# A change to a kernel

A Trainium2 kernel in raw Bass. Each change is traced through the code before it is run; then its result is given, and at the end why.

## The inputs

From the reference program:

~~~python
kernel_name = 'mk_seq_postln_d1_jaxref_r2_6e38d6'
~~~

The reference program's inputs, by name, type and shape:

~~~text
L0_attn_hidden_states: float32 [2, 4096, 512]
L0_attn_in_proj_w: float32 [2048, 512]
L0_attn_conv_w: float32 [1024, 1, 4]
L0_attn_conv_b: float32 [1024]
L0_attn_x_proj_w: float32 [96, 1024]
L0_attn_dt_proj_w: float32 [1024, 64]
L0_attn_dt_proj_b: float32 [1024]
L0_attn_A_log: float32 [1024, 16]
L0_attn_D: float32 [1024]
L0_attn_out_proj_w: float32 [512, 1024]
L0_ffn_W1: float32 [2048, 512]
L0_ffn_b1: float32 [2048]
L0_ffn_W2: float32 [512, 2048]
L0_ffn_b2: float32 [512]
~~~

## The kernel

This version passes the check below. Parts that the changes do not touch are left out, as marked.

~~~python
from contextlib import ExitStack
import concourse.bass as bass
from concourse import mybir
F32 = mybir.dt.float32
F32R = mybir.dt.float32r
ALU = mybir.AluOpType
ACT = mybir.ActivationFunctionType
AX = mybir.AxisListType
P = 128
BATCH, SEQ, DM = 2, 4096, 512
DI, NS, KC, DTR = 1024, 16, 4, 64
DFF = 2048
TC = 512
CHUNKS = BATCH * SEQ // TC
CPB = SEQ // TC
NB = DI // P
KM = DM // P
TB = TC // P
XD = DTR + 2 * NS
NJ = DFF // P
EPS_LN = 1e-5
EPS_Q = 1e-5
class Chunk:
    def __init__(self, i, j, bases=None):
        self.i, self.j, self.par, self.bases = i, j, j % 2, bases
    def count(self, per_chunk, count):
        base = self.bases[per_chunk] if self.bases else self.i * (2 * per_chunk)
        return base + (self.j * per_chunk + count)
    def token(self):
        return self.i * TC + (self.par * SEQ + self.j // 2 * TC)
    def near(self, d):
        return Chunk(self.i, self.j + d, self.bases)
def wait(eng, sem, chunk, per_chunk, count):
    value = chunk.count(per_chunk, count)
    if not isinstance(value, int) or value > 0:
        eng.wait_ge(sem, value)
def walk(eng, body):
    body(Chunk(0, 0), True, False)
    with eng.Fori(0, CHUNKS // 2 - 1) as i:
        bases = {n: eng.snap(i * (2 * n)) for n in COUNTS}
        for j in (1, 2):
            body(Chunk(i, j, bases), False, False)
# ... lines 43 to 49 stand in the diff
BB_RING = 4
def h_user_before(u):
# ... lines 52 to 57 left out
def pe_slots():
# ... lines 59 to 63 left out
        for i, at in ((1, (68, 69, 70, 71)), (2, (72, 73, 74, 75)), (3, (76, 77, 86, 87)), (4, (100, 101, 102, 103)),
                      (5, (104, 105, 106, 107)), (6, (108, 109, 110, 111)), (7, (112, 113, 114, 115))):
            slots[at[n]] = [("z", i, (n,))]
    for n in range(NB):
        for tb in range(TB):
            slots[4 + NB * tb + n] = [("o", tb, (n,))]
        slots[78 + n] = [("xd", 0, (n,))]
        slots[92 + n] = [("dt", n, ())]
# ... lines 72 to 103 stand in the diff
        for kind, i, _ in SLOTS[at]:
            if (kind, i) not in order:
# ... lines 106 to 116 stand in the diff
        wout = sb("wout", [P, NB, DM])
        wxp = sb("wxp", [P, NB, XD])
        wdt = sb("wdt", [DTR, DI])
        ident = sb("ident", [P, P])
# ... lines 121 to 125 left out
        ones = sb("ones_pair", [P, 2])
        epsln = sb("epsln", [P, 1])
        xt = sb("xt", [P, 2, KM, TC])
# ... lines 129 to 136 left out
        dtx = sb("dtx", [P, NB, TC])
        ya = sb("ya", [P, TB, 2 * P])
        ch = sb("ch", [P, 2, TB, 2 * P])
        bb = sb("bb", [P, BB_RING, TC])
        dbu = sb("dbu", [P, 2, 2, TC])
        h = sb("h", [P, 3, 2, TC])
        soft = sb("soft", [P, 2, 2, TC])
        rounded = sb("rounded", [P, 2, 2, TC])
        carry = sb("carry", [P, 2, NS, NB])
        ct = sb("ct", [P, 2, TB, NS])
        stats = sb("stats", [P, TB, 6])
        mv = sb("mv", [P, TB, 2])
        lnv = sb("lnv", [P, TB])
# ... lines 150 to 161 stand in the diff
        xt_in = sem("xt_in")
        x_in = sem("x_in")
# ... lines 164 to 166 left out
        consts_set = sem("consts_set")
        ident_zero = sem("ident_zero")
        ident_set = sem("ident_set")
# ... lines 170 to 187 left out
        dt_ready = sem("dt_ready")
        dtx_ready = sem("dtx_ready")
        decay_ready = sem("decay_ready")
        dbu_ready = sem("dbu_ready")
        scanned = sem("scanned")
        carried = sem("carried")
        ht_full = sem("ht_full")
        ch_ready = sem("ch_ready")
# ... lines 196 to 198 left out
        y_read = sem("y_read")
        gated = sem("gated")
        stats_ready = sem("stats_ready")
        stats_seen = sem("stats_seen")
        mv_ready = sem("mv_ready")
        lnv_ready = sem("lnv_ready")
# ... lines 205 to 210 stand in the diff
        N_SUMS = len(BY_ACT)
        N_YA = TB * len(BY_DVE)
        TAPS = NB * (KC - 1)
        def wait_full(eng, kind, chunk, i):
            wait(eng, full[kind], chunk, KINDS[kind], i + 1)
# ... lines 216 to 221 stand in the diff
                sp.dma_start(xt[:, f.par, :, :], x_cm.rearrange("(k p) t -> p k t", p=P)[:, :, bass.ds(token, TC)])\
                    .then_inc(xt_in, 16)
            def load_win(kind, i):
                block_of = i + (NB if kind == "z" else 0)
                slot = (i + 1) % 2 if kind == "x" else i % 2
                sp.dma_start(win[:, slot, :, :], w_in[block_of]).then_inc(win_in[kind][i % 2], 16)
# ... lines 228 to 232 left out
            def store_b(f):
                wait_read(sp, "xd", f, 0)
                sp.dma_start(b_rows[f.par, :, :], xdbl[DTR:DTR + NS, :]).then_inc(b_out, 16)
# ... lines 236 to 238 left out
                    .then_inc(x1_out, 16)
            def load_x(p, token):
# ... lines 241 to 246 stand in the diff
            load_win("x", 1)
            sp.dma_start(cw[:, :, :], conv_w).then_inc(weights_in, 16)
            for dst, src in ((cb, conv_b), (bdt, b_dt), (dsk, d_skip)):
                sp.dma_start(dst[:, :], src).then_inc(weights_in, 16)
            sp.dma_start(aneg[:, :, :], a_log).then_inc(alog_in, 16)
# ... lines 252 to 258 left out
            def chunk(c, is_first, is_last):
# ... lines 260 to 262 left out
                for u in range(UNITS):
# ... lines 264 to 284 left out
                    for i, at in ((1, 38), (2, 40), (3, 42), (4, 44), (5, 50), (6, 58), (7, 60)):
                        if u == at:
# ... lines 287 to 290 left out
                            elif i == 2:
                                wait_full(sp, "z", c, 0)
# ... lines 293 to 305 stand in the diff
            nc.gpsimd.memset(epsln[:, :], EPS_LN).then_inc(consts_set, 1)
            nc.gpsimd.memset(ident[:, :], 0.0).then_inc(ident_zero, 1)
            pool.wait_ge(consts_set, 2)
            pool.wait_ge(ident_zero, 1)
            nc.gpsimd.affine_select(out=ident[:, :], in_=ident[:, :], compare_op=ALU.not_equal, fill=1.0,
                                    base=0, pattern=[[-1, P]], channel_multiplier=1).then_inc(ident_set, 1)
            def gate(p, i):
                if i % 2 == 0:
                    wait(pool, z_ready, p, NP, i // 2 + 1)
                wait(pool, y_read, p, NB, i + 1)
                nc.gpsimd.tensor_tensor(x[:, p.par, i, :], x[:, p.par, i, :], z[:, i, :], ALU.mult).then_inc(gated, 1)
# ... lines 317 to 358 left out
            def chunk(c, is_first, is_last):
                p, f = c.near(-1), c.near(1)
                for u in range(UNITS):
# ... lines 362 to 366 left out
                    wait(pool, bb_in[u % BB_RING], c, UNITS // BB_RING * 16, (u // BB_RING + 1) * 16)
                    if n == 0:
                        wait(pool, dtx_ready, c, NB, 2 * q + 2)
                    wait(pool, scanned, c, SCANS, 2 * (u - 1))
# ... lines 371 to 376 stand in the diff
                        add_corr(f)
                    if u in EXCESS_AT:
# ... lines 379 to 387 left out
                    for i in GATE_AT.get(u, ()):
                        if i < NB - 2:
                            gate(c, i)
                        elif not is_first:
# ... lines 392 to 398 stand in the diff
            nc.scalar.activation(aneg[:, :, :], aneg[:, :, :], ACT.Exp).then_inc(a_exp, 1)
            act.wait_ge(weights_in, 16 * N_WEIGHTS)
            act.wait_ge(consts_set, 2)
# ... lines 402 to 464 left out
            def norm_ln(p):
                wait(act, mv_ready, p, 1, 1)
                nc.scalar.activation(lnv[:, :], mv[:, :, 1], ACT.Ln, bias=epsln[:, :]).then_inc(lnv_ready, 1)
            def norm_exp(p):
                wait(act, lnv_ready, p, 1, 1)
                nc.scalar.activation(rstd[:, :], lnv[:, :], ACT.Exp, scale=-0.5).then_inc(rstd_ready, 1)
            def norm_apply(p, tb):
                wait(act, shift_ready, p, 1, 1)
                nc.scalar.activation(xres[:, tb, :], xres[:, tb, :], ACT.Identity, bias=shift[:, tb:tb + 1],
                                     scale=rstd[:, tb:tb + 1]).then_inc(x1_ready, 1)
# ... lines 475 to 488 left out
            def chunk(c, is_first, is_last):
                p, f = c.near(-1), c.near(1)
                for u in range(UNITS):
                    for k in range(2):
# ... lines 493 to 528 left out
                        if not is_first:
                            for tb in NORM_AT.get(at, ()):
                                norm_apply(p, tb)
# ... lines 532 to 544 stand in the diff
            nc.vector.tensor_scalar(aneg[:, :, :], aneg[:, :, :], -1.0, None, ALU.mult).then_inc(a_set, 1)
            nc.vector.memset(hist[:, :, :, :], 0.0).then_inc(state_zero, 1)
# ... lines 547 to 568 left out
            def softplus_lift(f, q):
                wait(dve, e_ready, f, NP, q + 1)
                nc.vector.scalar_tensor_tensor(dt[:, f.par, pair(q), :], dt[:, f.par, pair(q), :], 0.0,
                                               soft[:, q % 2, :, :], ALU.max, ALU.add).then_inc(lifted, 1)
            def softplus_sum(f, q):
                wait(dve, excess_ready, f, NP, q + 1)
                nc.vector.scalar_tensor_tensor(dt[:, f.par, pair(q), :], soft[:, q % 2, :, :], 0.0,
                                               dt[:, f.par, pair(q), :], ALU.min, ALU.add).then_inc(dt_ready, 1)
# ... lines 577 to 588 stand in the diff
                a = BY_DVE.index(u)
                n = u % NS
# ... lines 591 to 609 left out
            def residual(p, tb):
                if tb == 0:
                    wait(dve, x_in, p, 16, 16)
                wait_full(dve, "o", p, tb)
                nc.vector.tensor_tensor(xres[:, tb, :], G[BANK["o", tb]][:, :], xres[:, tb, :], ALU.add)\
                    .then_inc(read["o"], 1)
            def norm_stats(p, tb):
                wait_read(dve, "o", p, tb)
                nc.vector.bn_stats(stats[:, tb, :], xres[:, tb, :]).then_inc(stats_ready, 1)
            def norm_sums(p):
                wait(dve, stats_ready, p, TB, TB)
                dve.sem_inc(stats_seen, 1)
                for tb in range(TB):
                    ins = nc.vector.bn_aggr(mv[:, tb, :], stats[:, tb, :])
                ins.then_inc(mv_ready, 1)
            def norm_shift(p):
# ... lines 626 to 631 stand in the diff
                    conv_tap(first, i, back)
                conv_save(first, i)
# ... lines 634 to 638 left out
            def chunk(c, is_first, is_last):
                p, f = c.near(-1), c.near(1)
                def between(at):
# ... lines 642 to 668 left out
                    if not is_first:
                        if at in RESIDUAL_AT:
                            residual(p, RESIDUAL_AT[at])
                        for tb in STATS_AT.get(at, ()):
                            norm_stats(p, tb)
                        if at == NORM_SUMS_AT:
# ... lines 675 to 680 stand in the diff
                    between(3 * u + 1)
# ... lines 682 to 695 stand in the diff
            def in_proj(kind, chunk, i, parts, room):
                slot = (i + 1) % 2 if kind == "x" else i % 2
# ... lines 698 to 702 left out
                for k in parts:
                    ins = nc.tensor.matmul(G[BANK[kind, i]][:, :], win[:, slot, k, :], xt[:, chunk.par, k, :],
# ... lines 705 to 727 left out
            def out_proj(p, tb, parts, room):
                if 0 in parts:
                    room("o", p, tb)
                for i in parts:
                    if tb == 0:
                        wait(pe, gated, p, NB, i + 1)
                    ins = nc.tensor.matmul(G[BANK["o", tb]][:, :], x[:, p.par, i, tb * P:(tb + 1) * P], wout[:, i, :],
                                           start=(i == 0), stop=(i == NB - 1))
                if NB - 1 in parts:
                    ins.then_inc(full["o"], 1)
# ... lines 738 to 771 left out
            def rooms(held):
                def room(kind, chunk, i):
                    bank = BANK[kind, i]
                    if held[bank]:
                        wait_read(pe, held[bank][0], held[bank][1], held[bank][2])
                    held[bank] = (kind, chunk, i)
                return room
            def last_z(p):
                held = [None, None]
                for i in (NB - 2, NB - 1):
                    held[BANK["z", i]] = ("z", p, i)
                return held
# ... lines 784 to 792 left out
            def chunk(c, is_first, is_last):
# ... lines 794 to 811 left out
                for u in range(UNITS):
# ... lines 813 to 815 left out
                    if u:
                        sum_over_n(c, u - 1)
# ... lines 818 to 1053 stand in the diff
                up(0)
# ... lines 1055 to 1072 stand in the diff
    import numpy as np
# ... lines 1074 to 1100 left out
~~~

## The check

Each version is built for the chip and then run in the instruction-level simulator with its race detector on. The run must end, and the outputs must be finite and agree with the reference within bounds. A version can fail by a data race, a semaphore race, a deadlock, NaN or inf, wrong values, a read of memory that it has not written, or a refusal by the build. The simulator fills memory that was never written with NaN and refuses most reads of bytes that still belong to an earlier tile.

## Change 1, to the kernel above

~~~diff
--- before.py
+++ after.py
@@ -43,7 +43,7 @@
     body(Chunk(CHUNKS // 2 - 1, 1), False, True)
 UNITS = (NB // 2) * NS
 NP = NB // 2
-BY_DVE = (9, 13, 21, 37, 38, 39, 51, 52, 53, 55, 57, 58)
+BY_DVE = (9, 10, 20, 37, 38, 39, 53, 54, 55, 59, 60, 61)
 BY_ACT = tuple(u for u in range(UNITS) if u not in BY_DVE)
 HALVES = 2 * UNITS
 H_SLOT = [u % 3 for u in range(UNITS - 4)] + [1, 0, 2, 1]
@@ -72,32 +72,29 @@
     slots[90] = [("ct", 0, ())]
     return slots
 SLOTS = pe_slots()
-TAKE_X = {41: 0, 44: 1, 47: 2, 52: 3, 57: 4, 60: 5, 65: 6, 68: 7}
-SILU_X_AT = 79
-TAKE_Z = {7: 0, 75: 1, 76: 2, 89: 3, 109: 4, 112: 5, 114: 6, 116: 7}
-TAKE_XD_AT, TAKE_CT_AT = 87, 92
-TAKE_DT = {94: (0, 1), 95: (2,), 96: (3,), 98: (4,), 100: (5,), 101: (6,), 103: (7,)}
-EXP_AT = {2: 2, 12: 3, 98: 0, 102: 1}
-LN_AT = {21: (2, 3), 105: (0, 1)}
-SILU_Z_AT = 117
-NORM_LN_AT = 105
-NORM_AT = {114: (0,), 115: (1,), 122: (2,), 124: (3,)}
-ADD_AT = {32: 9, 44: 13, 68: 21, 116: 37, 120: 38, 123: 39, 159: 51, 161: 52, 165: 53, 169: 55, 177: 57, 181: 58}
-CONV_AT = {65: ((0, 1),), 66: ((0, 2),), 67: ((0, 3),), 70: ((1, 1),), 71: ((1, 2),), 73: ((1, 3),), 76: ((2, 1),),
-           81: ((2, 2),), 82: ((2, 3),), 85: ((3, 1), (3, 2)), 88: ((3, 3),), 90: ((4, 1),), 91: ((4, 2),), 93: ((4,
-           3),), 94: ((5, 1),), 98: ((5, 2),), 99: ((5, 3),), 103: ((6, 1), (6, 2)), 105: ((6, 3),), 106: ((7, 1),),
-           107: ((7, 2),), 111: ((7, 3),)}
-ROUND_AT = {17: (2,), 22: (3,), 155: (0,), 160: (1,)}
-LIFT_AT = {20: (2,), 26: (3,), 155: (0,), 160: (1,)}
-DT_SUM_AT = {36: 2, 44: 3, 178: 0, 180: 1}
-SKIP_AT = {7: ((3, 0), (3, 1)), 54: ((0, 0),), 56: ((0, 1),), 105: ((1, 0), (1, 1)), 151: ((2, 0),), 154: ((2, 1),)}
-RESIDUAL_AT = {21: 0, 34: 1, 53: 2, 60: 3}
-STATS_AT = {75: (0,), 94: (1,), 107: (2,), 132: (3,)}
-NORM_SUMS_AT, SHIFT_AT = 160, 168
-EXCESS_AT = {12: 2, 14: 3, 55: 0, 56: 1}
-DTX_AT = {2: (2,), 11: (3,), 17: (4,), 19: (5,), 22: (6,), 31: (7,), 61: (0,), 62: (1,)}
-GATE_AT = {3: (6,), 6: (7,), 60: (0, 1), 61: (2,), 62: (3, 4), 63: (5,)}
-CORR_AT, FIX_AT = 7, 40
+TAKE_X = {41 + 4 * i: i for i in range(NB)}
+SILU_X_AT = 75
+TAKE_Z = {7: 0, 73: 1, 77: 2, 89: 3, 105: 4, 109: 5, 113: 6, 117: 7}
+TAKE_XD_AT, TAKE_CT_AT = 87, 93
+TAKE_DT = {95 + 2 * i: (2 * i, 2 * i + 1) for i in range(NB // 2)}
+EXP_AT = {97: 0, 101: 1, 7: 2, 11: 3}
+LN_AT = {107: (0, 1), 19: (2, 3)}
+SILU_Z_AT = 119
+NORM_LN_AT = 107
+NORM_AT = {113: (0,), 115: (1, 2), 117: (3,)}
+ADD_AT = {31: 9, 33: 10, 64: 20, 115: 37, 117: 38, 121: 39, 163: 53, 165: 54, 169: 55, 181: 59, 183: 60, 187: 61}
+CONV_AT = {65 + 6 * i: ((i, 1),) for i in range(NB)} | {67 + 6 * i: ((i, 2), (i, 3)) for i in range(NB)}
+ROUND_AT = {152: (0,), 158: (1,), 17: (2,), 23: (3,)}
+LIFT_AT = {152: (0,), 158: (1,), 17: (2,), 23: (3,)}
+DT_SUM_AT = {170: 0, 173: 1, 38: 2, 41: 3}
+SKIP_AT = {8: ((3, 0), (3, 1))} | {3 * (NS * (q + 1) + 2) + 2: ((q, 0), (q, 1)) for q in range(NP - 1)}
+RESIDUAL_AT = {3 * (7 + 4 * tb) + 2: tb for tb in range(TB)}
+STATS_AT = {117: (0, 1, 2, 3)}
+NORM_SUMS_AT, SHIFT_AT = 117, 164
+EXCESS_AT = {56: 0, 57: 1, 12: 2, 13: 3}
+DTX_AT = {60: (0,), 61: (1,), 4: (2,), 6: (3,), 18: (4,), 20: (5,), 22: (6,), 24: (7,)}
+GATE_AT = {61: (0, 1), 62: (2, 3), 63: (4, 5), 3: (6, 7)}
+CORR_AT, FIX_AT = 2, 38
 def banks():
     order = []
     for at in sorted(SLOTS):
@@ -106,11 +103,26 @@
                 order.append((kind, i))
     return {name: n % 2 for n, name in enumerate(order)}
 BANK = banks()
-def mixer_phase(nc, x_tm, x_cm, w_in, conv_w, conv_b, w_xp, w_dt, b_dt, a_log, d_skip, w_out, b_rows, x1):
+STATS_AFTER = {1: (0, 1), 2: (2, 3)}
+SUMS_AFTER, LN_AFTER, EXP_AFTER = 2, 4, 6
+APPLY_AFTER = {7: (0, 1), 8: (2, 3)}
+BIAS_AFTER = {9 + tb: tb for tb in range(TB)}
+LAST_SHIFT_AFTER = 7
+LAST_NORM_AFTER = {8: 0, 9: 1, 10: 2, 11: 3}
+BELOW_AFTER = {1: 5, 5: 6, 9: 7}
+QUANTISE_AFTER = {2: 5, 6: 6, 10: 7}
+WEIGHTS_AT = {6: 6, 8: 0, 10: 1, 22: 2, 24: 3, 26: 4, 28: 5, 36: 7}
+BIASES_AT = 7
+SUM_AT = {3 * u + 2: n for u, n in ((11, 6), (13, 0), (15, 1), (27, 2), (29, 3), (31, 4), (33, 5), (41, 7))}
+def layer(nc, x_tm, x_cm, w_in, conv_w, conv_b, w_xp, w_dt, b_dt, a_log, d_skip, w_out, b_rows, x1, w1, b1, w2, b2, out):
     ctx = ExitStack()
     with ctx:
+        where = {}
         def sb(name, shape, dt=F32):
+            where[name] = (nc.sbuf_base + 31) // 32 * 32
             return ctx.enter_context(nc.sbuf_tensor(name, shape, dt))
+        def over(name, shape, home, skip, dt=F32):
+            return nc.alloc_sbuf_tensor_at(name, shape, dt, offset=where[home] + skip)
         def sem(name):
             return ctx.enter_context(nc.semaphore(name))
         win = sb("win", [P, 2, KM, P])
@@ -150,12 +162,38 @@
         rstd = sb("rstd", [P, TB])
         shift = sb("shift", [P, TB])
         xdbl = rounded[0:XD, 1, 0, :]
+        HALF = 4 * NB // 2 * TC
+        homes = (("dt", 0), ("dt", HALF), ("soft", 0), ("rounded", 0), ("x", 0), ("x", HALF), ("xt", 0), ("dt", 2 * HALF))
+        raw = [over(f"raw{n}", [P, DFF], home, skip) for n, (home, skip) in enumerate(homes)]
+        wq = [over(f"wq{n}", [P, DFF], home, skip, F32R) for n, (home, skip) in enumerate(homes)]
+        w1q = wq[:KM]
+        w2q = [t[:, :].rearrange("p (j e) -> p j e", j=KM) for t in wq[KM:]]
+        below = over("below", [P, DFF], "dtx", 0)
+        xr = [over("xr0", [P, TB, DM], "xt", HALF), over("xr1", [P, TB, DM], "dt", 3 * HALF)]
+        xhi = over("xhi", [P, KM, TC], "dtx", HALF, F32R)
+        xlo = over("xlo", [P, KM, TC], "bb", 0, F32R)
+        hr = over("hr", [P, 2, TC], "h", 0)
+        hhi = over("hhi", [P, 2, TC], "h", HALF // 2, F32R)
+        hlo = over("hlo", [P, 2, TC], "h", HALF, F32R)
+        b2r = over("b2r", [P, DM], "wdt", 0)
+        small = iter(range(0, 4 * NB * XD, 4 * P))
+        all_ones = over("all_ones", [P, P], "wxp", next(small))
+        sums = over("sums", [P, 2 * KM], "wxp", next(small))
+        thr = over("thr", [P, 2, 2], "wxp", next(small))
+        b1c = over("b1c", [P, NJ], "wxp", next(small))
+        stats2 = over("stats2", [P, TB, 6], "wxp", next(small))
+        mv2 = over("mv2", [P, TB, 2], "wxp", next(small))
+        lnv2 = over("lnv2", [P, TB], "wdt", 4 * DM)
+        rstd2 = over("rstd2", [P, TB], "wdt", 4 * DM + 128)
         def pair(q):
             return slice(2 * q, 2 * q + 2)
         G = [ctx.enter_context(nc.psum_tensor(f"gemm{i}", [P, 512], F32)) for i in range(2)]
         DA = [ctx.enter_context(nc.psum_tensor(f"decay{i}", [P, TC], F32)) for i in range(2)]
         HT = [ctx.enter_context(nc.psum_tensor(f"ht{i}", [P, 2, 2 * P], F32)) for i in range(2)]
         Y = [ctx.enter_context(nc.psum_tensor(f"y{i}", [P, TC], F32)) for i in range(2)]
+        XT = DA
+        HP = [t[:, :, :].rearrange("p a b -> p (a b)") for t in HT]
+        OP = [Y[0], Y[1], G[0], G[1]]
         weights_in = sem("weights_in")
         alog_in = sem("alog_in")
         win_in = {kind: [sem(f"win_{kind}{i}") for i in range(2)] for kind in "xz"}
@@ -205,6 +243,32 @@
         rstd_ready = sem("rstd_ready")
         shift_ready = sem("shift_ready")
         x1_ready = sem("x1_ready")
+        raw_in = [sem(f"raw_in{n}") for n in range(2 * KM)]
+        bias_in = sem("bias_in")
+        sums_ready = sem("sums_ready")
+        ones_set = sem("ones_set")
+        total_ready = sem("total_ready")
+        thr_step = sem("thr_step")
+        below_ready = sem("below_ready")
+        quantised = sem("quantised")
+        rows_in = [sem("xr_in0"), sem("xr_in1")]
+        xt_full = sem("xt_full")
+        hi_ready = sem("hi_ready")
+        lo_ready = sem("lo_ready")
+        hp_full = sem("hp_full")
+        relu_done = sem("relu_done")
+        hhi_ready = sem("hhi_ready")
+        hlo_ready = sem("hlo_ready")
+        h_used = sem("h_used")
+        res_ready = sem("res_ready")
+        added = sem("added")
+        stats_ready2 = sem("stats_ready2")
+        stats_seen2 = sem("stats_seen2")
+        mv_ready2 = sem("mv_ready2")
+        lnv_ready2 = sem("lnv_ready2")
+        rstd_ready2 = sem("rstd_ready2")
+        y_ready = sem("y_ready")
+        stored = [sem("stored0"), sem("stored1")]
         N_WEIGHTS = 7
         SCANS = 2 * UNITS
         N_CH = 2 * len(BY_ACT)
@@ -216,6 +280,14 @@
         def wait_read(eng, kind, chunk, i):
             wait(eng, read[kind], chunk, KINDS[kind], i + 1)
         block = ctx.enter_context(nc.Block())
+        last = Chunk(CHUNKS // 2 - 1, 1)
+        PAIRS = CHUNKS // 2
+        def chunk_order(eng, body):
+            body(0, 0, 0, False)
+            with eng.Fori(0, PAIRS - 1) as i:
+                body(i, 2 * i + 1, 1, False)
+                body(i + 1, 2 * i + 2, 0, False)
+            body(PAIRS - 1, CHUNKS - 1, 1, True)
         @block.sync
         def _(sp):
             def load_xt(f, token):
@@ -241,6 +313,32 @@
                 wait(sp, x1_out, p, 16, 0)
                 sp.dma_start(xres[:, :, :], x_tm[bass.ds(token, TC), :].rearrange("(a p) e -> p a e", p=P))\
                     .then_inc(x_in, 16)
+            def load_weights(c, n):
+                p = c.near(-1)
+                if n in (0, 1):
+                    wait(sp, scanned, p, SCANS, SCANS)
+                    wait(sp, dtx_ready, p, NB, NB)
+                if n in (2, 3):
+                    wait(sp, dt_ready, c, NP, NP)
+                if n in (4, 5):
+                    wait_full(sp, "o", p, TB - 1)
+                if n == 6:
+                    wait_full(sp, "z", p, NB - 1)
+                if n == 7:
+                    wait(sp, scanned, c, SCANS, SCANS // 2)
+                if n < KM:
+                    sp.dma_start(raw[n][:, :], w1[n * P:(n + 1) * P, :]).then_inc(raw_in[n], 16)
+                else:
+                    part = w2[(n - KM) * KM * P:(n - KM + 1) * KM * P, :]
+                    sp.dma_start(raw[n][:, :].rearrange("p (j e) -> p j e", j=KM), part.rearrange("(j p) e -> p j e", p=P))\
+                        .then_inc(raw_in[n], 16)
+            def load_biases(c):
+                wait_full(sp, "dt", c, NB - 1)
+                sp.dma_start(b1c[:, :], b1).then_inc(bias_in, 16)
+                sp.dma_start(b2r[:, :], b2.rearrange("(o e) -> o e", o=1).to_broadcast([P, DM])).then_inc(bias_in, 16)
+            def load_rows(first, par):
+                sp.dma_start(xr[par][:, :, :], x1[bass.ds(first, TC), :].rearrange("(a p) e -> p a e", p=P))\
+                    .then_inc(rows_in[par], 16)
             first = Chunk(0, 0)
             load_xt(first, 0)
             load_win("x", 0)
@@ -293,13 +391,36 @@
                             load_win("z", i)
                     if u == 49 and not is_last:
                         store_b(f)
+                    if is_last:
+                        if u in WEIGHTS_AT:
+                            load_weights(c, WEIGHTS_AT[u])
+                        if u == BIASES_AT:
+                            load_biases(c)
                     if u == UNITS - 1 and not is_first:
                         store_x1(p, tok_p)
+                    if u == UNITS - 1 and is_last:
+                        wait_full(sp, "z", c, NB - 1)
+                        load_rows(0, 0)
             walk(sp, chunk)
-            last = Chunk(CHUNKS // 2 - 1, 1)
             load_x(last, last.token())
+            def store_rows(it, first, par):
+                sp.wait_ge(y_ready, it * TB + TB)
+                sp.dma_start(out[bass.ds(first, TC), :].rearrange("(a p) e -> p a e", p=P), xr[par][:, :, :])\
+                    .then_inc(stored[par], 16)
+            wait(sp, scanned, last, SCANS, SCANS)
+            load_rows(TC, 1)
             store_x1(last, last.token())
             wait(sp, x1_out, last, 16, 16)
+            with sp.Fori(0, PAIRS - 1) as i:
+                firsts = [sp.snap(i * (2 * TC) + par * TC) for par in range(4)]
+                for par in range(2):
+                    store_rows(2 * i + par, firsts[par], par)
+                    sp.wait_ge(stored[par], i * 16 + 16)
+                    load_rows(firsts[par + 2], par)
+            for par in range(2):
+                store_rows(CHUNKS - 2 + par, (CHUNKS - 2 + par) * TC, par)
+            for par in range(2):
+                sp.wait_ge(stored[par], PAIRS * 16)
         @block.gpsimd
         def _(pool):
             nc.gpsimd.memset(ones[:, :], 1.0).then_inc(consts_set, 1)
@@ -371,6 +492,9 @@
                     nc.gpsimd.tensor_tensor(dbu[:, u % 2, :, :], dtx[:, pair(q), :],
                                             bb[:, u % BB_RING:u % BB_RING + 1, :].to_broadcast([P, 2, TC]),
                                             ALU.mult).then_inc(dbu_ready, 1)
+                    if u == BIASES_AT and is_last:
+                        wait_full(pool, "dt", c, NB - 1)
+                        nc.gpsimd.memset(all_ones[:, :], 1.0).then_inc(ones_set, 1)
                     if u == CORR_AT and not is_last:
                         make_corr(f)
                     if u == FIX_AT and not is_last:
@@ -392,7 +516,8 @@
                             gate(p, i)
             walk(pool, chunk)
             for i in (NB - 2, NB - 1):
-                gate(Chunk(CHUNKS // 2 - 1, 1), i)
+                gate(last, i)
+            pool.sem_inc(added, TB)
         @block.scalar
         def _(act):
             act.wait_ge(alog_in, 16)
@@ -532,13 +657,47 @@
                         if at == SILU_Z_AT:
                             silu_z(c)
             walk(act, chunk)
-            last = Chunk(CHUNKS // 2 - 1, 1)
             for k in range(2):
                 scale_by_c(last, UNITS - 1, k)
-            norm_ln(last)
-            norm_exp(last)
-            for tb in range(TB):
-                norm_apply(last, tb)
+            wait(act, dbu_ready, last, UNITS, UNITS)
+            wait(act, carried, last, UNITS, UNITS - 2)
+            act.wait_ge(bias_in, 32)
+            def split_hi(it):
+                for k in range(KM):
+                    act.wait_ge(xt_full, it * KM + k + 1)
+                    nc.scalar.activation(xhi[:, k, :], XT[k % 2][:, :], ACT.Copy).then_inc(hi_ready, 1)
+            split_hi(0)
+            def rows_ln(done):
+                act.wait_ge(mv_ready2, done)
+                nc.scalar.activation(lnv2[:, :], mv2[:, :, 1], ACT.Ln, bias=epsln[:, :]).then_inc(lnv_ready2, 1)
+            def rows_exp(done):
+                act.wait_ge(lnv_ready2, done)
+                nc.scalar.activation(rstd2[:, :], lnv2[:, :], ACT.Exp, scale=-0.5).then_inc(rstd_ready2, 1)
+            def ffn_chunk(i, it, par, is_last):
+                is_first = isinstance(it, int) and it == 0
+                for j in range(NJ):
+                    act.wait_ge(hp_full, it * NJ + j + 1)
+                    if j >= 2:
+                        act.wait_ge(hlo_ready, it * NJ + j - 1)
+                    nc.scalar.activation(hr[:, j % 2, :], HP[j % 2][:, :], ACT.Relu, bias=b1c[:, j:j + 1])\
+                        .then_inc(relu_done, 1)
+                    if j == LN_AFTER:
+                        if is_first:
+                            norm_ln(last)
+                        else:
+                            rows_ln(it)
+                    if j == EXP_AFTER:
+                        if is_first:
+                            norm_exp(last)
+                        else:
+                            rows_exp(it)
+                    if is_first and j in LAST_NORM_AFTER:
+                        norm_apply(last, LAST_NORM_AFTER[j])
+                if not is_last:
+                    split_hi(it + 1)
+            chunk_order(act, ffn_chunk)
+            rows_ln(CHUNKS)
+            rows_exp(CHUNKS)
         @block.vector
         def _(dve):
             dve.wait_ge(a_exp, 1)
@@ -577,12 +736,14 @@
             def scan(c, u, j):
                 q, n = u // NS, u % NS
                 if j == 0:
-                    wait(dve, dbu_ready, c, UNITS, u + 1)
                     back, user = h_user_before(u)
                     wait(dve, ht_full, c.near(back), HALVES, 2 * user + 2)
                     wait(dve, carried, c.near(back), UNITS, user + 1)
+                    wait(dve, decay_ready, c, SCANS, 2 * u + 1)
+                    wait(dve, dbu_ready, c, UNITS, u + 1)
+                else:
+                    wait(dve, decay_ready, c, SCANS, 2 * u + 2)
                 i = 2 * q + j
-                wait(dve, decay_ready, c, SCANS, 2 * u + j + 1)
                 nc.vector.tensor_tensor_scan(h[:, H_SLOT[u], j, :], DA[j][:, :], dbu[:, u % 2, j, :],
                                              carry[:, c.par, n, i:i + 1], ALU.mult, ALU.add).then_inc(scanned, 1)
             def add_by_c(c, u):
@@ -626,6 +787,30 @@
                 wait(dve, rstd_ready, p, 1, 1)
                 nc.vector.scalar_tensor_tensor(shift[:, :], mv[:, :, 0], -1.0, rstd[:, :], ALU.mult, ALU.mult)\
                     .then_inc(shift_ready, 1)
+            def abs_sum(c, n):
+                wait_full(dve, "dt", c, NB - 1)
+                dve.wait_ge(raw_in[n], 16)
+                nc.vector.tensor_reduce(sums[:, n:n + 1], raw[n][:, :], AX.X, ALU.add, apply_absolute_value=True)\
+                    .then_inc(sums_ready, 1)
+            def thresholds(bank):
+                dve.wait_ge(total_ready, 1)
+                nc.vector.tensor_reduce(thr[:, :, 0], bank[:, 0:2 * KM].rearrange("p (w n) -> p w n", w=2), AX.X, ALU.add)\
+                    .then_inc(thr_step, 1)
+                dve.wait_ge(thr_step, 1)
+                nc.vector.tensor_scalar(thr[:, :, 0], thr[:, :, 0], 0.5 / (DFF * DM), 0.5 * EPS_Q, ALU.mult, ALU.add)\
+                    .then_inc(thr_step, 1)
+                dve.wait_ge(thr_step, 2)
+                nc.vector.tensor_scalar(thr[:, :, 1], thr[:, :, 0], -1.0, None, ALU.mult).then_inc(thr_step, 1)
+                dve.wait_ge(thr_step, 3)
+            def compare_below(n):
+                if n:
+                    dve.wait_ge(quantised, n)
+                nc.vector.tensor_scalar(below[:, :], raw[n][:, :], thr[:, n // KM, 1:2], None, ALU.is_lt)\
+                    .then_inc(below_ready, 1)
+            def quantise(n):
+                dve.wait_ge(below_ready, n + 1)
+                nc.vector.scalar_tensor_tensor(wq[n][:, :], raw[n][:, :], thr[:, n // KM, 0:1], below[:, :],
+                                               ALU.is_gt, ALU.subtract).then_inc(quantised, 1)
             first = Chunk(0, 0)
             for i in range(NB):
                 for back in (1, 2, 3):
@@ -675,6 +860,8 @@
                             norm_sums(p)
                         if at == SHIFT_AT:
                             norm_shift(p)
+                    if is_last and at in SUM_AT:
+                        abs_sum(c, SUM_AT[at])
                 for u in range(UNITS):
                     between(3 * u)
                     scan(c, u, 0)
@@ -682,14 +869,81 @@
                     scan(c, u, 1)
                     between(3 * u + 2)
             walk(dve, chunk)
-            last = Chunk(CHUNKS // 2 - 1, 1)
+            def split_lo(it):
+                for k in range(KM):
+                    dve.wait_ge(hi_ready, it * KM + k + 1)
+                    nc.vector.tensor_tensor(xlo[:, k, :], XT[k % 2][:, :], xhi[:, k, :].bitcast(F32), ALU.subtract)\
+                        .then_inc(lo_ready, 1)
+            def rows_residual(done, par):
+                dve.wait_ge(h_used, done * NJ)
+                dve.wait_ge(res_ready, done * TB)
+                for tb in range(TB):
+                    nc.vector.tensor_tensor(xr[par][:, tb, :], OP[tb][:, :], xr[par][:, tb, :], ALU.add).then_inc(added, 1)
+            def rows_stats(done, par, blocks):
+                for tb in blocks:
+                    dve.wait_ge(added, done * TB + tb + 1)
+                    nc.vector.bn_stats(stats2[:, tb, :], xr[par][:, tb, :]).then_inc(stats_ready2, 1)
+            def rows_sums(done):
+                dve.wait_ge(stats_ready2, done * TB)
+                dve.sem_inc(stats_seen2, 1)
+                for tb in range(TB):
+                    ins = nc.vector.bn_aggr(mv2[:, tb, :], stats2[:, tb, :])
+                ins.then_inc(mv_ready2, 1)
+            def rows_apply(done, par, blocks):
+                dve.wait_ge(rstd_ready2, done)
+                for tb in blocks:
+                    nc.vector.tensor_scalar(xr[par][:, tb, :], xr[par][:, tb, :], mv2[:, tb, 0:1],
+                                            rstd2[:, tb:tb + 1], ALU.subtract, ALU.mult).then_inc(y_ready, 1)
             for i in (NB - 2, NB - 1):
                 skip(last, i)
-            for tb in range(TB):
-                residual(last, tb)
-                norm_stats(last, tb)
+            thresholds(G[BANK["o", 1]])
+            for n in range(KM + 1):
+                compare_below(n)
+                quantise(n)
+                if n:
+                    residual(last, n - 1)
+                    norm_stats(last, n - 1)
+                if n == 2:
+                    wait(dve, carried, last, UNITS, UNITS - 2)
+                    split_lo(0)
             norm_sums(last)
-            norm_shift(last)
+            def ffn_chunk(i, it, par, is_last):
+                is_first = isinstance(it, int) and it == 0
+                if not is_first:
+                    rows_residual(it, 1 - par)
+                for j in range(NJ):
+                    dve.wait_ge(relu_done, it * NJ + j + 1)
+                    if j >= 2:
+                        dve.wait_ge(h_used, it * NJ + j - 1)
+                    nc.vector.tensor_copy(hhi[:, j % 2, :], hr[:, j % 2, :]).then_inc(hhi_ready, 1)
+                    dve.wait_ge(hhi_ready, it * NJ + j + 1)
+                    nc.vector.tensor_tensor(hlo[:, j % 2, :], hr[:, j % 2, :], hhi[:, j % 2, :].bitcast(F32),
+                                            ALU.subtract).then_inc(hlo_ready, 1)
+                    if is_first:
+                        if j in BELOW_AFTER:
+                            compare_below(BELOW_AFTER[j])
+                        if j in QUANTISE_AFTER:
+                            quantise(QUANTISE_AFTER[j])
+                        if j == LAST_SHIFT_AFTER:
+                            norm_shift(last)
+                    else:
+                        if j in STATS_AFTER:
+                            rows_stats(it, 1 - par, STATS_AFTER[j])
+                        if j == SUMS_AFTER:
+                            rows_sums(it)
+                        if j in APPLY_AFTER:
+                            rows_apply(it, 1 - par, APPLY_AFTER[j])
+                    if j in BIAS_AFTER:
+                        tb = BIAS_AFTER[j]
+                        nc.vector.tensor_tensor(xr[par][:, tb, :], xr[par][:, tb, :], b2r[:, :], ALU.add)\
+                            .then_inc(res_ready, 1)
+                if not is_last:
+                    split_lo(it + 1)
+            chunk_order(dve, ffn_chunk)
+            rows_residual(CHUNKS, 1)
+            rows_stats(CHUNKS, 1, range(TB))
+            rows_sums(CHUNKS)
+            rows_apply(CHUNKS, 1, range(TB))
         @block.tensor
         def _(pe):
             pe.wait_ge(ident_set, 1)
@@ -818,236 +1072,55 @@
                     elif not is_first:
                         sum_over_n(p, UNITS - 1)
             walk(pe, chunk)
-            last = Chunk(CHUNKS // 2 - 1, 1)
-            sum_over_n(last, UNITS - 1)
-            room = rooms(last_z(last))
-            for tb in range(TB):
-                out_proj(last, tb, range(NB), room)
-def ffn_phase(nc, x1, w1, b1, w2, b2, out):
-    ctx = ExitStack()
-    with ctx:
-        def sb(name, shape, dt=F32):
-            return ctx.enter_context(nc.sbuf_tensor(name, shape, dt))
-        def sem(name):
-            return ctx.enter_context(nc.semaphore(name))
-        w1q = sb("w1q", [P, KM, DFF], F32R)
-        w2q = sb("w2q", [P, NJ, DM], F32R)
-        raw = sb("raw", [P, 2, KM * DFF])
-        below = sb("below", [P, DFF])
-        ident = sb("ident2", [P, P])
-        ones = sb("ones", [P, P])
-        sums = sb("sums", [P, 2])
-        thr = sb("thr", [P, 2, 2])
-        b1c = sb("b1c", [P, NJ])
-        b2r = sb("b2r", [P, DM])
-        epsln = sb("epsln2", [P, 1])
-        xr = sb("xr", [P, 2, TB, DM])
-        xhi = sb("xhi", [P, KM, TC], F32R)
-        xlo = sb("xlo", [P, KM, TC], F32R)
-        hr = sb("hr", [P, 2, TC])
-        hhi = sb("hhi", [P, 2, TC], F32R)
-        hlo = sb("hlo", [P, 2, TC], F32R)
-        stats = sb("stats2", [P, TB, 6])
-        mv = sb("mv2", [P, TB, 2])
-        lnv = sb("lnv2", [P, TB])
-        rstd = sb("rstd2", [P, TB])
-        XT = [ctx.enter_context(nc.psum_tensor(f"xt_ps{i}", [P, TC], F32)) for i in range(2)]
-        HP = [ctx.enter_context(nc.psum_tensor(f"hidden_ps{i}", [P, TC], F32)) for i in range(2)]
-        OP = [ctx.enter_context(nc.psum_tensor(f"out_ps{i}", [P, DM], F32)) for i in range(TB)]
-        raw_in = sem("raw_in")
-        raw2_in = sem("raw2_in")
-        bias_in = sem("bias_in")
-        consts_set = sem("consts_set2")
-        ident_zero = sem("ident_zero2")
-        ident_set = sem("ident_set2")
-        sums_ready = sem("sums_ready")
-        total_ready = sem("total_ready")
-        thr_step = sem("thr_step")
-        below_ready = sem("below_ready")
-        quantised = sem("quantised")
-        x_in = [sem("xr_in0"), sem("xr_in1")]
-        xt_full = sem("xt_full")
-        hi_ready = sem("hi_ready")
-        lo_ready = sem("lo_ready")
-        hp_full = sem("hp_full")
-        relu_done = sem("relu_done")
-        hhi_ready = sem("hhi_ready")
-        hlo_ready = sem("hlo_ready")
-        h_used = sem("h_used")
-        res_ready = sem("res_ready")
-        added = sem("added")
-        stats_ready = sem("stats_ready2")
-        stats_seen = sem("stats_seen2")
-        mv_ready = sem("mv_ready2")
-        lnv_ready = sem("lnv_ready2")
-        rstd_ready = sem("rstd_ready2")
-        y_ready = sem("y_ready")
-        stored = [sem("stored0"), sem("stored1")]
-        block = ctx.enter_context(nc.Block())
-        PAIRS = CHUNKS // 2
-        @block.sync
-        def _(sp):
-            sp.dma_start(raw[:, 0, :].rearrange("p (k f) -> p k f", k=KM), w1.rearrange("(k p) f -> p k f", p=P))\
-                .then_inc(raw_in, 16)
-            sp.dma_start(raw[:, 1, :].rearrange("p (j e) -> p j e", j=NJ), w2.rearrange("(j p) e -> p j e", p=P))\
-                .then_inc(raw2_in, 16)
-            sp.dma_start(b1c[:, :], b1).then_inc(bias_in, 16)
-            sp.dma_start(b2r[:, :], b2.rearrange("(o e) -> o e", o=1).to_broadcast([P, DM])).then_inc(bias_in, 16)
-            def load(first, par):
-                sp.dma_start(xr[:, par, :, :], x1[bass.ds(first, TC), :].rearrange("(a p) e -> p a e", p=P))\
-                    .then_inc(x_in[par], 16)
-            def store(it, first, par):
-                sp.wait_ge(y_ready, it + 1)
-                sp.dma_start(out[bass.ds(first, TC), :].rearrange("(a p) e -> p a e", p=P), xr[:, par, :, :])\
-                    .then_inc(stored[par], 16)
-            load(0, 0)
-            load(TC, 1)
-            with sp.Fori(0, PAIRS - 1) as i:
-                firsts = [sp.snap(i * (2 * TC) + par * TC) for par in range(4)]
-                for par in range(2):
-                    store(2 * i + par, firsts[par], par)
-                    sp.wait_ge(stored[par], i * 16 + 16)
-                    load(firsts[par + 2], par)
-            for par in range(2):
-                store(CHUNKS - 2 + par, (CHUNKS - 2 + par) * TC, par)
-            for par in range(2):
-                sp.wait_ge(stored[par], PAIRS * 16)
-        @block.gpsimd
-        def _(pool):
-            nc.gpsimd.memset(epsln[:, :], EPS_LN).then_inc(consts_set, 1)
-            nc.gpsimd.memset(ones[:, :], 1.0).then_inc(consts_set, 1)
-            nc.gpsimd.memset(ident[:, :], 0.0).then_inc(ident_zero, 1)
-            pool.wait_ge(ident_zero, 1)
-            nc.gpsimd.affine_select(out=ident[:, :], in_=ident[:, :], compare_op=ALU.not_equal, fill=1.0,
-                                    base=0, pattern=[[-1, P]], channel_multiplier=1).then_inc(ident_set, 1)
-            pool.sem_inc(added, TB)
-        def chunk_order(eng, body):
-            with eng.Fori(0, PAIRS - 1) as i:
-                for par in range(2):
-                    body(i, 2 * i + par, par, False)
-            body(PAIRS - 1, CHUNKS - 2, 0, False)
-            body(PAIRS - 1, CHUNKS - 1, 1, True)
-        @block.scalar
-        def _(act):
-            act.wait_ge(bias_in, 32)
-            act.wait_ge(consts_set, 2)
-            def split_hi(it):
-                for k in range(KM):
-                    act.wait_ge(xt_full, it * KM + k + 1)
-                    nc.scalar.activation(xhi[:, k, :], XT[k % 2][:, :], ACT.Copy).then_inc(hi_ready, 1)
-            split_hi(0)
-            def chunk(i, it, par, last):
-                for j in range(NJ):
-                    act.wait_ge(hp_full, it * NJ + j + 1)
-                    if j >= 2:
-                        act.wait_ge(hlo_ready, it * NJ + j - 1)
-                    nc.scalar.activation(hr[:, j % 2, :], HP[j % 2][:, :], ACT.Relu, bias=b1c[:, j:j + 1])\
-                        .then_inc(relu_done, 1)
-                if not last:
-                    split_hi(it + 1)
-                act.wait_ge(mv_ready, it + 1)
-                nc.scalar.activation(lnv[:, :], mv[:, :, 1], ACT.Ln, bias=epsln[:, :]).then_inc(lnv_ready, 1)
-                act.wait_ge(lnv_ready, it + 1)
-                nc.scalar.activation(rstd[:, :], lnv[:, :], ACT.Exp, scale=-0.5).then_inc(rstd_ready, 1)
-            chunk_order(act, chunk)
-        @block.vector
-        def _(dve):
-            dve.wait_ge(raw_in, 16)
-            nc.vector.tensor_reduce(sums[:, 0:1], raw[:, 0, :], AX.X, ALU.add, apply_absolute_value=True)\
-                .then_inc(sums_ready, 1)
-            dve.wait_ge(raw2_in, 16)
-            nc.vector.tensor_reduce(sums[:, 1:2], raw[:, 1, :], AX.X, ALU.add, apply_absolute_value=True)\
-                .then_inc(sums_ready, 1)
-            dve.wait_ge(total_ready, 1)
-            nc.vector.tensor_scalar(thr[:, :, 0], XT[0][:, 0:2], 0.5 / (DFF * DM), 0.5 * EPS_Q, ALU.mult, ALU.add)\
-                .then_inc(thr_step, 1)
-            dve.wait_ge(thr_step, 1)
-            nc.vector.tensor_scalar(thr[:, :, 1], thr[:, :, 0], -1.0, None, ALU.mult).then_inc(thr_step, 1)
-            dve.wait_ge(thr_step, 2)
-            for w in range(2):
-                wq = (w1q if w == 0 else w2q)[:, :, :].rearrange("p a b -> p (a b)")
-                for c in range(KM):
-                    part = slice(c * DFF, (c + 1) * DFF)
-                    n = w * KM + c
-                    if n:
-                        dve.wait_ge(quantised, n)
-                    nc.vector.tensor_scalar(below[:, :], raw[:, w, part], thr[:, w, 1:2], None, ALU.is_lt)\
-                        .then_inc(below_ready, 1)
-                    dve.wait_ge(below_ready, n + 1)
-                    nc.vector.scalar_tensor_tensor(wq[:, part], raw[:, w, part], thr[:, w, 0:1], below[:, :],
-                                                   ALU.is_gt, ALU.subtract).then_inc(quantised, 1)
-            def split_lo(it):
-                for k in range(KM):
-                    dve.wait_ge(hi_ready, it * KM + k + 1)
-                    nc.vector.tensor_tensor(xlo[:, k, :], XT[k % 2][:, :], xhi[:, k, :].bitcast(F32), ALU.subtract)\
-                        .then_inc(lo_ready, 1)
-            split_lo(0)
-            def chunk(i, it, par, last):
-                for j in range(NJ):
-                    dve.wait_ge(relu_done, it * NJ + j + 1)
-                    if j >= 2:
-                        dve.wait_ge(h_used, it * NJ + j - 1)
-                    nc.vector.tensor_copy(hhi[:, j % 2, :], hr[:, j % 2, :]).then_inc(hhi_ready, 1)
-                    dve.wait_ge(hhi_ready, it * NJ + j + 1)
-                    nc.vector.tensor_tensor(hlo[:, j % 2, :], hr[:, j % 2, :], hhi[:, j % 2, :].bitcast(F32),
-                                            ALU.subtract).then_inc(hlo_ready, 1)
-                    if j >= 8 and j < 8 + TB:
-                        tb = j - 8
-                        nc.vector.tensor_tensor(xr[:, par, tb, :], xr[:, par, tb, :], b2r[:, :], ALU.add)\
-                            .then_inc(res_ready, 1)
-                if not last:
-                    split_lo(it + 1)
-                dve.wait_ge(h_used, it * NJ + NJ)
-                dve.wait_ge(res_ready, it * TB + TB)
-                for tb in range(TB):
-                    nc.vector.tensor_tensor(xr[:, par, tb, :], OP[tb][:, :], xr[:, par, tb, :], ALU.add).then_inc(added, 1)
-                for tb in range(TB):
-                    dve.wait_ge(added, it * TB + TB + tb + 1)
-                    nc.vector.bn_stats(stats[:, tb, :], xr[:, par, tb, :]).then_inc(stats_ready, 1)
-                dve.wait_ge(stats_ready, it * TB + TB)
-                dve.sem_inc(stats_seen, 1)
-                for tb in range(TB):
-                    ins = nc.vector.bn_aggr(mv[:, tb, :], stats[:, tb, :])
-                ins.then_inc(mv_ready, 1)
-                dve.wait_ge(rstd_ready, it + 1)
-                for tb in range(TB):
-                    ins = nc.vector.tensor_scalar(xr[:, par, tb, :], xr[:, par, tb, :], mv[:, tb, 0:1],
-                                                  rstd[:, tb:tb + 1], ALU.subtract, ALU.mult)
-                ins.then_inc(y_ready, 1)
-            chunk_order(dve, chunk)
-        @block.tensor
-        def _(pe):
-            pe.wait_ge(consts_set, 2)
-            pe.wait_ge(sums_ready, 2)
-            nc.tensor.matmul(XT[0][:, 0:2], ones[:, :], sums[:, :], start=True, stop=True).then_inc(total_ready, 1)
-            pe.wait_ge(ident_set, 1)
-            pe.wait_ge(quantised, 2 * KM)
-            def transposes(it, par, i, blocks):
-                pe.wait_ge(x_in[par], i * 16 + 16)
+            def transpose_rows(it, par, i, blocks):
+                pe.wait_ge(rows_in[par], i * 16 + 16)
                 for k in blocks:
                     if k >= 2:
                         pe.wait_ge(lo_ready, it * KM + k - 1)
                     for tb in range(TB):
                         ins = nc.tensor.transpose(XT[k % 2][:, tb * P:(tb + 1) * P],
-                                                  xr[:, par, tb, k * P:(k + 1) * P], ident[:, :])
+                                                  xr[par][:, tb, k * P:(k + 1) * P], ident[:, :])
                     ins.then_inc(xt_full, 1)
-            transposes(0, 0, 0, range(KM))
-            def chunk(i, it, par, last):
+            sum_over_n(last, UNITS - 1)
+            room = rooms(last_z(last))
+            room("o", last, 1)
+            pe.wait_ge(sums_ready, 2 * KM)
+            pe.wait_ge(ones_set, 1)
+            nc.tensor.matmul(G[BANK["o", 1]][:, 0:2 * KM], all_ones[:, :], sums[:, :], start=True, stop=True)\
+                .then_inc(total_ready, 1)
+            wait(pe, scanned, last, SCANS, SCANS)
+            transpose_rows(0, 0, 0, range(2))
+            room = rooms(last_z(last))
+            for tb in range(TB):
+                if tb == 1:
+                    pe.wait_ge(thr_step, 1)
+                    transpose_rows(0, 0, 0, range(2, KM))
+                out_proj(last, tb, range(NB), room)
+            for tb in (TB - 2, TB - 1):
+                wait_read(pe, "o", last, tb)
+            wait(pe, y_read, last, NB, NB)
+            wait(pe, ch_ready, last, N_CH, N_CH)
+            def ffn_chunk(i, it, par, is_last):
+                is_first = isinstance(it, int) and it == 0
                 def up(j):
                     if j >= 2:
                         pe.wait_ge(relu_done, it * NJ + j - 1)
+                    if is_first and j == 0:
+                        pe.wait_ge(quantised, KM)
                     for k in range(KM):
                         for part in (xhi, xlo):
-                            ins = nc.tensor.matmul(HP[j % 2][:, :], w1q[:, k, j * P:(j + 1) * P], part[:, k, :],
+                            ins = nc.tensor.matmul(HP[j % 2][:, :], w1q[k][:, j * P:(j + 1) * P], part[:, k, :],
                                                    start=(k == 0 and part is xhi), stop=(k == KM - 1 and part is xlo))
                     ins.then_inc(hp_full, 1)
                 def down(j):
+                    if is_first and j % KM == 0:
+                        pe.wait_ge(quantised, KM + j // KM + 1)
                     pe.wait_ge(hlo_ready, it * NJ + j + 1)
                     for tb in range(TB):
                         if j == 0:
                             pe.wait_ge(added, it * TB + tb + 1)
                         for part in (hhi, hlo):
-                            ins = nc.tensor.matmul(OP[tb][:, :], part[:, j % 2, tb * P:(tb + 1) * P], w2q[:, j, :],
+                            ins = nc.tensor.matmul(OP[tb][:, :], part[:, j % 2, tb * P:(tb + 1) * P], w2q[j // KM][:, j % KM, :],
                                                    start=(j == 0 and part is hhi), stop=(j == NJ - 1 and part is hlo))
                     ins.then_inc(h_used, 1)
                 pe.wait_ge(lo_ready, it * KM + KM)
@@ -1055,18 +1128,17 @@
                 for j in range(NJ):
                     if j + 1 < NJ:
                         up(j + 1)
-                    if j == NJ - 2 and not last:
-                        transposes(it + 1, 1 - par, i + par, range(2))
+                    if j == NJ - 2 and not is_last:
+                        transpose_rows(it + 1, 1 - par, i + par, range(2))
                     down(j)
-                    if j == NJ - 2 and not last:
-                        transposes(it + 1, 1 - par, i + par, range(2, KM))
-            chunk_order(pe, chunk)
+                    if j == NJ - 2 and not is_last:
+                        transpose_rows(it + 1, 1 - par, i + par, range(2, KM))
+            chunk_order(pe, ffn_chunk)
 def build(nc, x_tm, x_cm, w_in, conv_w, conv_b, w_xp, w_dt, b_dt, a_log, d_skip, w_out, w1, b1, w2, b2, out):
     nc.disable_value_cache = True
     b_rows = nc.dram_tensor("b_rows", [2, NS, TC], F32, kind="Internal").ap()
     x1 = nc.dram_tensor("x1", [BATCH * SEQ, DM], F32, kind="Internal").ap()
-    mixer_phase(nc, x_tm, x_cm, w_in, conv_w, conv_b, w_xp, w_dt, b_dt, a_log, d_skip, w_out, b_rows, x1)
-    ffn_phase(nc, x1, w1, b1, w2, b2, out)
+    layer(nc, x_tm, x_cm, w_in, conv_w, conv_b, w_xp, w_dt, b_dt, a_log, d_skip, w_out, b_rows, x1, w1, b1, w2, b2, out)
 def kernel(L0_attn_hidden_states, L0_attn_in_proj_w, L0_attn_conv_w, L0_attn_conv_b, L0_attn_x_proj_w,
            L0_attn_dt_proj_w, L0_attn_dt_proj_b, L0_attn_A_log, L0_attn_D, L0_attn_out_proj_w,
            L0_ffn_W1, L0_ffn_b1, L0_ffn_W2, L0_ffn_b2):
~~~

### Trace

**Step 1. The hunks in order.**
- Schedule tables: new `BY_DVE`, `*_AT` values, for the mixer loop.
- `layer` replaces `mixer_phase`. `over` places tensors at offsets inside live ones: `raw`/`wq`, `below`, `xr`, `xhi`, `xlo`, `hr`/`hhi`/`hlo`, `b2r`, and small tensors in `wxp`/`wdt`. PSUM: `XT = DA`, `HP` on `HT`, `OP = [Y[0], Y[1], G[0], G[1]]`.
- New semaphores, `chunk_order` with a peeled first trip.
- SP: `load_weights`, `load_biases`, `load_rows`, `store_rows`.
- Pool: `all_ones` memset, `sem_inc(added, TB)` after the gates.
- ACT: tail replaced by `split_hi` and `ffn_chunk`, with the last chunk's norm inside.
- `scan`: waits reordered.
- DVE: `abs_sum` in the last chunk, then thresholds, quantising, the last residuals, `split_lo(0)`, `ffn_chunk`.
- PE: total matmul, first row transposes, last `out_proj`, `ffn_chunk`.
- `ffn_phase` is removed; `build` calls `layer`.

**Step 2. Overlay sizes.** `HALF = 4 * NB // 2 * TC` = 4·8//2·512 = 8192 bytes. `raw` is 2048·4 = 8192. The uses of `dt` and `x` give two parities of 8·512·4 = 16384 bytes each, so offsets 0 and HALF are parity 0, and 2·HALF and 3·HALF are parity 1. `soft` and `rounded` are 2·2·512·4 = 8192. `xt` is two halves of 8192. `h` is 3·2·512·4 = 12288, which holds `hr` at 0, `hhi` at 4096 and `hlo` at 8192. The `small` iterator gives 3072/512 = 6 places for six tensors, each at most 512 bytes. `b2r` takes 2048 of `wdt`'s 4096, and `lnv2` and `rstd2` follow. All fit.

**Step 3. Are the weight loads early for their homes?** The last chunk is `Chunk(7, 1)`, parity 1, so p has parity 0.
- n = 0, 1 overwrite p's `dt`: all p's scans and `dtx_ready` are awaited.
- n = 2, 3 wait `dt_ready` of c, four counts, after which `soft` and `rounded` have no softplus user left.
- n = 4, 5 wait `full["o"]` of p, tb 3: the matmuls that read p's `x` are complete.
- n = 6 waits p's last z, the reader of `xt` parity 0.
- n = 7 waits `SCANS // 2` = 64 scans of c, which is q = 0 and 1, exactly blocks 0 to 3 of parity 1.

Each printed reader is covered. Readers in left-out lines (`xdbl`'s, for one) cannot be checked here.

**Step 4. The small tensors in `wxp`.** `abs_sum`, the `all_ones` memset and `load_biases` each wait `wait_full(..., "dt", c, NB - 1)`. The `xd` and `dt` matmuls that read `wxp` and `wdt` precede that count on PE. The Trainium skill says matmuls start and complete in program order, so these reads are over. `sums` columns 0 to 7 are all in `SUM_AT`: 6, 0, 1, 2, 3, 4, 5, 7. PE waits `sums_ready` ≥ 8, so no column is read unwritten.

**Step 5. `scan`.** For j = 0 the four waits remain in another order, decay at 2u+1. For j = 1 it waits 2u+2. DVE still gets every wait before the instruction that needs it, and the order of blocking waits on one queue affects only time here.

**Step 6. The total matmul.** PE does `room("o", last, 1)`, which waits for the z that holds that bank, then waits `sums_ready` 8 and `ones_set` 1, and raises `total_ready`. DVE, after the skips, runs `thresholds`, which waits `total_ready` 1 and raises `thr_step` to 3. The first step is the read of the bank, and PE waits `thr_step` 1 before `out_proj(last, 1)`. That bank is not overwritten early by tb = 1. tb = 0 uses the other one if consecutive "o" names alternate as `n % 2`; the slots give "o" 0 to 3 in order, so they do.

**Step 7. The PE tail by hand.** `wait(pe, scanned, last, SCANS, SCANS)` and then `transpose_rows(0, 0, 0, range(2))`: k = 0 and 1 have no `lo_ready` wait; `xt_full` reaches 2. Then:
- tb = 0: `out_proj(last, 0, ...)`, and `full["o"]` for the last chunk reaches 1.
- tb = 1: `pe.wait_ge(thr_step, 1)`, then `transpose_rows(0, 0, 0, range(2, KM))`. At k = 2: `pe.wait_ge(lo_ready, it * KM + k - 1)` = 0 + 2 − 1 = 1. At k = 3 the value is 2.
- Only after both does `out_proj(last, 1, ...)` raise `full["o"]` to 2.

So who raises `lo_ready` to 1?

**Step 8. The DVE tail by hand.** `lo_ready` is incremented only in `split_lo`. Its first call is `split_lo(0)`, inside the loop `for n in range(KM + 1)`:
- n = 0: compare, quantise; nothing else.
- n = 1: compare, quantise, `residual(last, 0)` waits `full["o"]` count 1, which PE gives at tb = 0; `norm_stats(last, 0)`.
- n = 2: compare, quantise, then `residual(last, 1)`, whose `wait_full(dve, "o", p, tb)` asks for `i + 1` = 2. Only after this and `norm_stats(last, 1)` comes `if n == 2:` and `split_lo(0)`.

Count 2 needs `out_proj(last, 1)`. PE stands before it at `lo_ready` ≥ 1. DVE stands at `full["o"]` ≥ 2 with `lo_ready` at 0.

**Step 9. Can anything break the circle?** ACT's `split_hi(0)` serves k = 0 and 1 once `xt_full` is 2 and raises `hi_ready` to 2, then waits for `xt_full` 3. It never touches `lo_ready`. Pool and SP increment neither semaphore. `full["o"]` is a running count: the in-loop `out_proj` slots serve p, and the last chunk's own "o" groups are issued only in the tail. The base in `Chunk.count` includes the earlier chunks, so surplus counts from p cannot stand in. Both waits are unconditional and both queues stop at them, so the circle closes on every schedule that gets there.

**Step 10. Do PE and DVE get that far?** PE needs `rows_in[0]` 16: `load_rows(0, 0)` is issued at the last unit after the last z is full, and it reads rows that chunk 0 stored long before. DVE needs the raw loads of n = 0 to 2, already needed by the sums. `below` on `dtx` is written after the final scans, which follow `dbu_ready` 64, so Pool has finished with `dtx`. `xhi` is written after ACT's own `dbu_ready` wait. Nothing printed faults before the stop.

**Step 11. Remaining places.** `HP` on `HT` is guarded by `ch_ready` and, for DVE's reads, by `quantised` 4. `OP` is guarded by `y_read`, `wait_read` of "o" and Pool's four counts on `added`. `hr` on `h` follows `carried` and `hp_full`. The count `UNITS - 2` rests on a carry routine in left-out lines. No further finding here.

**Step 12. Weighing.** The overlays are well guarded where visible. The order in the tail is certain to lock: PE at `lo_ready` ≥ 1, DVE at `full["o"]` ≥ 2 for the last chunk, each holding what the other awaits. The mixer loop's new tables cannot be fully traced, but no printed line makes them fail earlier. The forecast is a hang after the last mixer chunk.

Verdict before the run: it deadlocks (chance of passing: 4 in 100).

### Result

The version deadlocked.

~~~text
DeadlockException: Deadlock detected!
simulate(): machine quiescent with 46 timeline(s) still parked — deadlock:
  core 0 I-10869: parked on SemWait { wait: SyncWait { sync_type: semaphore, id: 182, ant_name: Some("xt_full"), wait_mode: sem_ge_imm, wait_value: Some(3), wait_reg: None }, receive_overhead_ns: 8 }
  core 0 I-1488: parked on SemWait { wait: SyncWait { sync_type: semaphore, id: 164, ant_name: Some("x1_ready"), wait_mode: sem_ge_imm, wait_value: Some(64), wait_reg: None }, receive_overhead_ns: 0 }
  core 0 I-17978: parked on SemWait { wait: SyncWait { sync_type: semaphore, id: 124, ant_name: Some("o_full"), wait_mode: sem_ge_imm, wait_value: Some(62), wait_reg: None }, receive_overhead_ns: 7 }
  core 0 I-27555: parked on SemWait { wait: SyncWait { sync_type: semaphore, id: 184, ant_name: Some("lo_ready"), wait_mode: sem_ge_imm, wait_value: Some(1), wait_reg: None }, receive_overhead_ns: 29 }
[cut]
~~~

## Trying a fix

Steps 7 to 9 found this. The line `o_full` 62 = 15·4 + 2 is DVE in `residual(last, 1)`, `lo_ready` 1 is PE at k = 2, `xt_full` 3 is ACT in `split_hi(0)`, and `x1_ready` 64 is SP in the last `store_x1`.

~~~diff
--- before.py
+++ after.py
@@ -904,5 +904,5 @@
                     residual(last, n - 1)
                     norm_stats(last, n - 1)
-                if n == 2:
+                if n == 1:
                     wait(dve, carried, last, UNITS, UNITS - 2)
                     split_lo(0)
~~~

After `residual(last, 0)`, which needs only the count from tb = 0, `split_lo(0)` now raises `lo_ready` to 1 and 2, so PE transposes k = 2 and 3 and reaches `out_proj(last, 1)`. The total of every semaphore is unchanged, and the `carried` and `hi_ready` waits still guard `xlo`. The first fault should be gone. The main risk is a race hidden behind it, in the overlays or in left-out lines. Chance of passing: 83 in 100.

The patched version passed the check.

The pass confirms that moving the call ends the circle and that nothing behind it fails in the simulator; the patched version was not run on a chip. It cures the fault and gives up no part of the change. "needs only the count from tb = 0" leaves out `x_in`, which `residual(last, 0)` also awaits. Of the two waits said to guard `xlo`, the printed lines bear out only `hi_ready`: `xlo` lies on `bb`, and ACT raises `hi_ready` only after its `dbu_ready` wait, while the `carried` wait belongs to the tensors on `h`. Moving PE's second transposes to tb = 2, with `thr_step` left at tb = 1, would also open the circle by the printed lines; it was not run.

## Why change 1 failed

The deciding rule is that of the queues, and the parked waits bear it out: each queue issues its instructions in order and stops at an unmet `wait_ge`. The passing kernel ran the transposes in a separate `ffn_phase`, with no `out_proj` behind them. A chip would hang too: the waits are in the program, and the Trainium skill's page "Debugging Trainium Hangs" names unsatisfiable semaphore waits as a usual cause (not run).

The trace in hindsight. The forecast of a deadlock was right. Steps 7 and 8 decided it, and step 9 correctly saw where ACT would stop. Step 6 rests partly on left-out slot lines for "the slots give "o" 0 to 3 in order". Step 3 leaves the `xdbl` readers open, and step 11 leaves the `carried` count open. The failing run settles that this version reaches the tail without an earlier reported fault. The patched version differs from it only in the call's place, so in the simulator those overlays held.

To carry over. When a change interleaves two producer–consumer chains on the same pair of queues, write out each queue's waits and increments in order and check that no waits close a circle, through two queues or more, each standing before the increment that the next one needs. Here PE's transposes before `out_proj(last, 1)` and DVE's `split_lo(0)` after `residual(last, 1)` were the pair to compare.
